# A change to a kernel

A Trainium2 kernel in Tile. Each change is traced through the code before it is run; then its result is given, and at the end why.

## The inputs

From the reference program:

~~~python
kernel_name = 'mk_adj_ffn_d1_adj_512_3b07e3'
def setup_inputs(seed: int = 0):
    np.random.seed(seed)
    _w = jnp.asarray
    def _rec_inputs():
        import jax
        import jax.numpy as jnp
        _gk = jax.random.key(seed)
        x = -0.0005207 + 1.001 * jax.random.normal(jax.random.fold_in(_gk, 1), (4096, 512), jnp.float32)
        _w = (1.0 + jnp.arange(4096, dtype=jnp.float32)) ** -0.5
        _w = _w / _w.mean()
        _pij = jnp.clip(0.00390625 * _w[:, None] * _w[None, :], 0.0, 1.0)
        _a = jax.random.uniform(jax.random.fold_in(_gk, 2), (4096, 4096)) < _pij
        _af = _a.astype(jnp.float32)
        adj = _af
        return x, adj
    x, adj = _rec_inputs()
    def _L0_gnn_setup():
        import jax, jax.numpy as jnp
        import numpy as np
        N = 4096
        INPUT_DIM = 512
        KEY_DIM = 64
        OUT_DIM = 512
        N_HEADS = 8
        IDENTITY_BIAS = 0.01
        MASK_VAL = 1e+16
        def _xavier(key, shape, gain=np.sqrt(2.0)):
            std = gain * np.sqrt(2.0 / (shape[-2] + shape[-1]))
            return jax.random.normal(key, shape, dtype=jnp.float32) * np.float32(std)
        key = jax.random.key(seed)
        kx, ka, kk, kq, kv, ko = jax.random.split(key, 6)
        node_matrix = jax.random.normal(kx, (N, INPUT_DIM), dtype=jnp.float32)
        adjacency_matrix = jax.random.bernoulli(ka, 0.01, (N, N)).astype(jnp.float32)
        Wks = _xavier(kk, (N_HEADS, INPUT_DIM, KEY_DIM))
        Wqs = _xavier(kq, (N_HEADS, INPUT_DIM, KEY_DIM))
        Wvs = _xavier(kv, (N_HEADS, INPUT_DIM, KEY_DIM))
        Wo = _xavier(ko, (N_HEADS, KEY_DIM, OUT_DIM))
        return {'node_matrix': node_matrix, 'adjacency_matrix': adjacency_matrix, 'Wks': Wks, 'Wqs': Wqs, 'Wvs': Wvs, 'Wo': Wo}
    _L0_gnn_all = _L0_gnn_setup()
    _L0_gnn_in = {k: v for k, v in _L0_gnn_all.items() if k in ('Wks', 'Wqs', 'Wvs', 'Wo', )}
    del _L0_gnn_all
    def _L0_ffn_setup():
        import jax, jax.numpy as jnp
        import numpy as np
        B, T, D = (4, 2048, 512)
        E, H, K = (8, 512, 2)
        key = jax.random.key(seed)
        ks = jax.random.split(key, 8)
        s_in = 1.0 / np.sqrt(D)
        s_h = 1.0 / np.sqrt(H)
        return {'x': jax.random.normal(ks[0], (B, T, D), dtype=jnp.float32), 'Wg': jax.random.uniform(ks[1], (D, E), jnp.float32, -s_in, s_in), 'bg': jax.random.uniform(ks[2], (E,), jnp.float32, -s_in, s_in), 'W1': jax.random.uniform(ks[3], (E, D, H), jnp.float32, -s_in, s_in), 'b1': jax.random.uniform(ks[4], (E, H), jnp.float32, -s_in, s_in), 'W2': jax.random.uniform(ks[5], (E, H, H), jnp.float32, -s_h, s_h), 'b2': jax.random.uniform(ks[6], (E, H), jnp.float32, -s_h, s_h)}
    _L0_ffn_all = _L0_ffn_setup()
    _L0_ffn_in = {k: v for k, v in _L0_ffn_all.items() if k in ('Wg', 'bg', 'W1', 'b1', 'W2', 'b2', )}
    del _L0_ffn_all
    return {
        "x": x,
        "adj": adj,
        "L0_gnn_Wks": _L0_gnn_in["Wks"],
        "L0_gnn_Wqs": _L0_gnn_in["Wqs"],
        "L0_gnn_Wvs": _L0_gnn_in["Wvs"],
        "L0_gnn_Wo": _L0_gnn_in["Wo"],
        "L0_ffn_Wg": _L0_ffn_in["Wg"],
        "L0_ffn_bg": _L0_ffn_in["bg"],
        "L0_ffn_W1": _L0_ffn_in["W1"],
        "L0_ffn_b1": _L0_ffn_in["b1"],
        "L0_ffn_W2": _L0_ffn_in["W2"],
        "L0_ffn_b2": _L0_ffn_in["b2"],
    }
~~~

## The kernel

This version passes the check below. Parts that the changes do not touch are left out, as marked.

~~~python
from contextlib import ExitStack
import concourse.bass as bass
import concourse.tile as tile
from concourse import mybir
from concourse.bass import ts
from concourse.masks import make_identity
from concourse._compat import with_exitstack
F32 = mybir.dt.float32
BF16 = mybir.dt.bfloat16
I32 = mybir.dt.int32
U16 = mybir.dt.uint16
AF = mybir.ActivationFunctionType
ALU = mybir.AluOpType
AX = mybir.AxisListType
PSUM = bass.MemoryType.PSUM
DRAM = bass.MemoryType.DRAM
P = 128
# ... lines 18 to 21 left out
ROOM = [
# ... lines 23 to 45 left out
):
    nc = tc.nc
    dram = ctx.enter_context(tc.tile_pool(name="dram", bufs=1, space=DRAM))
    flag_d = dram.tile([1, 1], I32, name="flag_d")
    fast(tc, dram, flag_d, x, adj, Wks, Wqs, Wvs, Wo, Wg, bg, W1, b1, W2, b2, out)
    with tc.tile_pool(name="flag", bufs=1) as fp:
# ... lines 52 to 62 left out
def _fast(ctx, tc, dram, flag_d, x, adj, Wks, Wqs, Wvs, Wo, Wg, bg, W1, b1, W2, b2, out):
    nc = tc.nc
    N, D = x.shape
    H, _, KD = Wks.shape
    E, _, HID = W1.shape
    DC = D // P
    HC = HID // P
    NT = N // P
    TB = 512
    TPB = TB // P
    NP = H * KD // P
    HD = H * KD
    NW = P // 16
    GL = 4
# ... lines 77 to 79 left out
    HALF = P // 2
    R = N + P
    NB = (2 * N + E * (P - 1)) // P
    W = D + 4
    ctx.enter_context(tc.manual_schedule())
    kv_d = dram.tile([N + 1, KVW], I32, name="kv_d")
    q_d = dram.tile([P, NP, N], F32, name="q_d")
    xs_d = dram.tile([E * R + P, W], F32, name="xs_d")
    const = ctx.enter_context(tc.tile_pool(name="const", bufs=1))
# ... lines 89 to 107 left out
    for i in range(NT):
        idx.append(const.tile([P, sum(ROOM[i])], I32, name=f"idx{i}"))
# ... lines 110 to 118 left out
    before = const.tile([P, E, E], F32, name="before")
# ... lines 120 to 126 left out
    def queue_lists(i, ohp, rp, psp, ptag):
        T = sum(ROOM[i])
        hold = {}
        def rows():
# ... lines 131 to 141 left out
            hold["ps"] = psp.tile([P, 2, T], F32, tag=ptag, name=f"pidx_{i}")
# ... lines 143 to 160 left out
        step = 8
# ... lines 162 to 165 left out
    def places(g, ind, lp, psp, ptag):
# ... lines 167 to 186 left out
        rank = lp.tile([P, GL, 3, NT], F32, tag="rank", name=f"rank_{g}")
# ... lines 188 to 204 left out
        place = lp.tile([P, GL, NT], F32, tag="place", name=f"place_{g}")
# ... lines 206 to 238 left out
    with ExitStack() as s1:
# ... lines 240 to 249 left out
        lp = s1.enter_context(tc.tile_pool(name="places", bufs=1))
# ... lines 251 to 264 left out
        work = s1.enter_context(tc.tile_pool(name="p1", bufs=2))
        block = s1.enter_context(tc.tile_pool(name="p1b", bufs=1))
        ps_t = s1.enter_context(tc.tile_pool(name="ps1t", bufs=1, space=PSUM))
        ps_m = s1.enter_context(tc.tile_pool(name="ps1m", bufs=3, space=PSUM))
# ... lines 269 to 329 left out
                xTs[b] = block.tile([P, DC, TB], F32, tag="xT", bufs=2, name=f"xT_{b}")
# ... lines 331 to 348 left out
        def keep_masks(i, pwd):
# ... lines 350 to 363 left out
            if i == NT // 2 - 1 or i == NT - 1:
                h0 = 0 if i < NT // 2 else NT // 2
# ... lines 366 to 372 left out
        LEAD = 4
        upto = [0] + [min(NT, -(-(i + 1) * NT // (NT - LEAD))) for i in range(NT)]
# ... lines 375 to 377 left out
        for i in range(NT):
# ... lines 379 to 381 left out
            while loaded < min(NT, upto[i + 1] + 2):
# ... lines 383 to 391 left out
            got = [(k, masks(k)) for k in range(upto[i], upto[i + 1])]
            run_jobs(4)
            for k, pwd in got:
                keep_masks(k, pwd)
            xT = xTs[b]
            pk = ps_m.tile([P, HD], F32, tag="mm", name=f"pk_{i}")
            pv = ps_m.tile([P, HD], F32, tag="mm", name=f"pv_{i}")
            for c in range(DC):
                nc.tensor.matmul(
                    pk, xT[:, c, ts(t, P)], w["k"][:, c, :], start=(c == 0), stop=(c == DC - 1)
                )
            for c in range(DC):
                nc.tensor.matmul(
                    pv, xT[:, c, ts(t, P)], w["v"][:, c, :], start=(c == 0), stop=(c == DC - 1)
# ... lines 406 to 408 left out
            kvr = work.tile([P, 2 * HD], F32, tag="kvr", name=f"kvr_{i}")
            nc.scalar.copy(kvr[:, :HD], pk)
            nc.vector.tensor_copy(kvr[:, HD:], pv)
            nc.sync.dma_start(out=kv_d[1 + i * P : 1 + (i + 1) * P, : 2 * HD], in_=kvr.bitcast(I32))
            run_jobs(3)
            if t == TPB - 1:
                qT = block.tile([P, NP, TB], F32, tag="qT", name=f"qT_{b}")
                for p in range(NP):
                    pq = ps_m.tile([P, TB], F32, tag="mm", name=f"pq_{b}_{p}")
                    for c in range(DC):
                        nc.tensor.matmul(
                            pq, w["q"][:, c, ts(p, P)], xT[:, c, :],
                            start=(c == 0), stop=(c == DC - 1),
                        )
                    nc.scalar.mul(qT[:, p, :], pq, KD ** -0.5)
                nc.sync.dma_start(out=q_d[:, :, ts(b, TB)], in_=qT)
        run_jobs(len(list_jobs))
    tail = ctx.enter_context(tc.tile_pool(name="tail", bufs=1))
    wff = ctx.enter_context(tc.tile_pool(name="wff", bufs=1))
    w1 = wff.tile([P, E, DC, HID], F32, name="w1")
    xs_ = {}
# ... lines 430 to 450 stand in the diff
            a_ = [("a", k) for k in range(ta)]
            b_ = [("b", ta + tm + k) for k in range(tb)]
            while a_ or b_:
                if a_:
                    order.append(a_.pop(0))
# ... lines 456 to 478 stand in the diff
        def gather(s):
            st = steps[s]
            g = kvp.tile([P, KVW], I32, tag="kv", name=f"kv_{s}")
            i = st["i"]
            if st["kind"] == "own":
                nc.sync.dma_start(
                    out=g[:, : 2 * HD], in_=kv_d[1 + i * P : 1 + (i + 1) * P, : 2 * HD]
                )
            else:
                nc.gpsimd.indirect_dma_start(
                    out=g, out_offset=None, in_=kv_d,
                    in_offset=bass.IndirectOffsetOnAxis(
                        ap=idx[i][:, st["at"] : st["at"] + 1], axis=0
                    ),
# ... lines 493 to 503 stand in the diff
            g, i = st["kv"], st["i"]
            pk = ps_k.tile([P, NP, P], F32, tag="k", name=f"pkT_{s}")
            for p in range(NP):
                nc.tensor.transpose(pk[:, p, :], g[:, ts(p, P)], ident)
            kT = step.tile([P, NP, P], F32, tag="kT", name=f"kT_{s}")
            nc.scalar.copy(kT, pk)
            st["kT"] = kT
            if st["kind"] == "own":
                wv, bv = own_words[:, i, :], bits
            else:
                wv = st["wv"][:, i * NW : (i + 1) * NW]
                bv = bits
                if st["kind"] == "a":
                    wv, bv = wv[:, : NW // 2], bits[:, : NW // 2]
                elif st["kind"] == "b":
                    wv, bv = wv[:, NW // 2 :], bits[:, NW // 2 :]
            nw = bv.shape[1]
            t = step.tile([P, NW, 16], U16, tag="t", bufs=4, name=f"t_{s}")
            nc.vector.tensor_tensor(
                t[:, :nw], wv.unsqueeze(2).to_broadcast([P, nw, 16]), bv, op=ALU.bitwise_and
            )
            st["t"] = t[:, :nw].rearrange("p w k -> p (w k)")
            if st["kind"] == "own":
                m = step.tile([P, P], F32, tag="m", bufs=2, name=f"m_{s}")
                nc.vector.scalar_tensor_tensor(
                    m, st["t"], 0.0, eye, op0=ALU.is_gt, op1=ALU.add
# ... lines 530 to 563 stand in the diff
                nc.vector.scalar_tensor_tensor(
# ... lines 565 to 606 stand in the diff
            [NT - 4, NT - 3], [NT - 2], [NT - 1]
        ]
        group_of = {i: g for g, m in enumerate(groups) for i in m}
        gst = {}
        def end_of(i, n):
            hold = {}
            def copy_o():
                o = mid.tile([P, NP, P], F32, tag="osb", name=f"osb_{i}")
                nc.scalar.copy(o, os_[i])
                hold["o"] = o
            def flip(k):
                pt = ps_m.tile([P, 4, P], F32, tag="m", name=f"paT_{i}_{k}")
                for h in range(4):
                    nc.tensor.transpose(pt[:, h, :], accs[i][:, 4 * k + h, :], ident)
                nc.vector.tensor_reduce(
                    sums[:, i, 4 * k : 4 * k + 4], pt, axis=AX.X, op=ALU.add
                )
            def spread():
# ... lines 625 to 631 stand in the diff
                for p in range(NP):
                    nc.tensor.transpose(pr[:, p, :], hold["rb"][:, ts(p, P)], ident)
                on = mid.tile([P, NP, P], F32, tag="on", name=f"on_{i}")
                nc.vector.tensor_mul(on, hold["o"], pr)
                hold["on"] = on
            def project(c):
                if c == 0:
                    hold["py"] = ps_m.tile([P, D], F32, tag="m", name=f"py_{i}")
                nc.tensor.matmul(
                    hold["py"], hold["on"][:, c, :], wo[:, c, :],
                    start=(c == 0), stop=(c == NP - 1),
                )
            def residual():
                g = group_of[i]
                m = groups[g]
                xi = xs_[i][:, :D]
                nc.vector.tensor_add(xi, xi, hold["py"])
                nc.sync.dma_start(out=out[ts(i, P), :], in_=xi)
                if g not in gst:
                    gst[g] = small.tile([P, 2, 4], F32, tag="mvg", name=f"mvg_{g}")
                k = m.index(i)
# ... lines 653 to 669 stand in the diff
            hold = {}
            def root():
                mv = gst[g]
                var = small.tile([P, 4], F32, tag="var", name=f"var_{g}")
                nc.vector.tensor_scalar_add(var[:, :G], mv[:, 1, :G], EPS)
                half = small.tile([P, 4], I32, tag="half", name=f"half_{g}")
                nc.vector.tensor_single_scalar(
                    half[:, :G], var[:, :G].bitcast(I32), 1, op=ALU.logical_shift_right
                )
                y = small.tile([P, 4], F32, tag="root", name=f"root_{g}")
                nc.vector.tensor_scalar(
                    y[:, :G].bitcast(I32), half[:, :G], -1.0, float(RSQRT_MAGIC),
                    op0=ALU.mult, op1=ALU.add,
                )
                nc.vector.tensor_scalar_mul(var[:, :G], var[:, :G], -0.5)
                for k in range(3):
                    t = small.tile([P, 4], F32, tag="rt", name=f"rt_{g}_{k}")
                    nc.vector.tensor_mul(t[:, :G], y[:, :G], y[:, :G])
                    nc.vector.tensor_mul(t[:, :G], t[:, :G], var[:, :G])
                    nc.vector.scalar_tensor_tensor(
                        y[:, :G], t[:, :G], 1.5, y[:, :G], op0=ALU.add, op1=ALU.mult
                    )
                hold["y"] = y
                hold["l"] = small.tile([P, 4, E], F32, tag="l", name=f"l_{g}")
            def norm(k):
                xi = xs_[m[k]]
                nc.vector.tensor_scalar(
                    xi[:, :D], xi[:, :D], gst[g][:, 0, k : k + 1], hold["y"][:, k : k + 1],
                    op0=ALU.subtract, op1=ALU.mult,
                )
                nc.gpsimd.iota(xi[:, D : D + 1].bitcast(I32), pattern=[[0, 1]],
                               base=m[k] * P, channel_multiplier=1)
            def flip(k):
                i = m[k]
# ... lines 704 to 710 stand in the diff
                i = m[k]
                pl = ps_m.tile([P, E], F32, tag="m", name=f"pl_{i}")
                for c in range(DC):
                    nc.tensor.matmul(
                        pl, hold["xT", k][:, c, :], wg[:, c, :],
                        start=(c == 0), stop=(c == DC - 1),
# ... lines 717 to 737 stand in the diff
                nc.vector.tensor_single_scalar(chosen[:, :G], r, 2.0, op=ALU.is_lt)
                upto = small_tile("upto", [5, E], BF16)
                nc.vector.tensor_copy(upto[:, 0], count)
# ... lines 741 to 772 stand in the diff
                nc.vector.reciprocal(w2_[:, 0, :G], more[:, :G])
                nc.vector.tensor_mul(w2_[:, 1, :G], less[:, :G], w2_[:, 0, :G])
                nc.vector.tensor_sub(w2_[:, 0, :G], w2_[:, 0, :G], w2_[:, 1, :G])
                for k in range(G):
                    xi = xs_[m[k]]
                    nc.vector.tensor_copy(xi[:, D + 1 : D + 2], slot[:, 0, k : k + 1])
                    nc.vector.tensor_copy(xi[:, D + 2 : D + 4], w2_[:, :, k])
            def scatter(k, j):
                nc.gpsimd.memset(tick, 0.0)
                s = nc.gpsimd.indirect_dma_start(
                    out=xs_d,
                    out_offset=bass.IndirectOffsetOnAxis(
                        ap=hold["slot"][:, j, k : k + 1], axis=0
                    ),
                    in_=xs_[m[k]], in_offset=None,
                )
                for t in scatters:
                    tc.declare_no_dep(s.ins, t.ins, reason="other rows")
                scatters.append(s)
            at(n, root)
# ... lines 793 to 806 stand in the diff
                    n += 1
        AHEAD = 8
        tick = small.tile([1, 1], F32, bufs=1, name="tick")
        wo = mid.tile([P, NP, D], F32, name="wo")
        nc.scalar.dma_start(
            out=wo, in_=Wo.rearrange("h k o -> (h k) o").rearrange("(c p) o -> p c o", p=P)
# ... lines 813 to 819 stand in the diff
            while issued < min(upto, S):
                st = steps[issued]
                if st["k"] == 0:
                    if st["i"] == 0:
                        load_q(0)
                    if st["i"] + 1 < NT:
                        load_q(st["i"] + 1)
                gather(issued)
                issued += 1
# ... lines 829 to 835 stand in the diff
        turn_upto(3)
# ... lines 837 to 856 stand in the diff
                for e in range(E):
                    nc.scalar.dma_start(
                        out=w2[:, e], in_=W2[e].rearrange("(c p) f -> p c f", p=P)
                    )
            n += 1
        pn = ps_m.tile([P, E], F32, tag="m", name="pn")
        nc.tensor.matmul(pn, ones, count, start=True, stop=True)
        number = tail.tile([P, E], F32, name="number")
        nc.vector.tensor_copy(number, pn)
        fl = tail.tile([P, NT, H], F32, name="fl")
        nc.vector.tensor_single_scalar(fl, sums, SUM_MIN, op=ALU.is_ge)
        nc.vector.scalar_tensor_tensor(
# ... lines 869 to 871 left out
        nc.vector.tensor_reduce(
            fine[:, 0:1], fl.rearrange("p t h -> p (t h)"), axis=AX.X, op=ALU.min
        )
        nc.vector.tensor_reduce(fine[:, 1:2], over, axis=AX.X, op=ALU.max)
# ... lines 876 to 880 left out
        bad_i = tail.tile([1, 1], I32, name="bad_i")
        nc.vector.tensor_single_scalar(bad_i, pb[:1], 0.5, op=ALU.is_gt)
        nc.sync.dma_start(out=flag_d, in_=bad_i)
        full = tail.tile([P, NT], F32, name="full")
        nc.gpsimd.iota(full, pattern=[[P, NT]], base=0, channel_multiplier=0,
                       allow_small_or_imprecise_dtypes=True)
        more = tail.tile([P, E, NT], F32, name="more")
        nc.vector.tensor_tensor(
            more, number.unsqueeze(2).to_broadcast([P, E, NT]),
            full.unsqueeze(1).to_broadcast([P, E, NT]), op=ALU.is_gt,
        )
        tiles_e = tail.tile([P, E], F32, name="tiles_e")
        nc.vector.tensor_reduce(tiles_e, more, axis=AX.X, op=ALU.add)
        none = tail.tile([P, E], F32, name="none")
        nc.vector.memset(none, 0.0)
        upto = tail.tile([P, E], F32, name="upto_e")
        nc.vector.tensor_tensor_scan(
            upto, tiles_e, none, initial=0.0, op0=ALU.add, op1=ALU.add
# ... lines 899 to 903 left out
        nc.vector.tensor_tensor(
            past, nth.unsqueeze(2).to_broadcast([P, NB, E]),
            upto.unsqueeze(1).to_broadcast([P, NB, E]), op=ALU.is_ge,
        )
        expert = tail.tile([P, NB], F32, name="expert")
        nc.vector.tensor_reduce(expert, past, axis=AX.X, op=ALU.add)
        nc.vector.tensor_mul(past, past, tiles_e.unsqueeze(1).to_broadcast([P, NB, E]))
        first = tail.tile([P, NB], F32, name="first")
        nc.vector.tensor_reduce(first, past, axis=AX.X, op=ALU.add)
# ... lines 913 to 930 left out
    for e in range(E):
        last = nc.values_load(
# ... lines 933 to 939 left out
    with ExitStack() as s4:
        work = s4.enter_context(tc.tile_pool(name="p4", bufs=2))
# ... lines 942 to 944 left out
        ps_t = s4.enter_context(tc.tile_pool(name="ps_t", bufs=2, space=PSUM))
# ... lines 946 to 961 left out
        def turn(b):
# ... lines 963 to 965 left out
            xT = work.tile([P, DC, P], F32, tag="xT", name=f"xT4_{b}")
# ... lines 967 to 1027 left out
def general(ctx, tc, x, adj, Wks, Wqs, Wvs, Wo, Wg, bg, W1, b1, W2, b2, out):
    nc = tc.nc
    N, D = x.shape
    H, _, KD = Wks.shape
    E, _, HID = W1.shape
    DC = D // P
    HC = HID // P
    NT = N // P
    TB = 512
    NTB = N // TB
    TPB = TB // P
    NP = H * KD // P
# ... lines 1040 to 1043 left out
    const = ctx.enter_context(tc.tile_pool(name="const", bufs=1))
    dram = ctx.enter_context(tc.tile_pool(name="dram", bufs=1, space=DRAM))
# ... lines 1046 to 1070 left out
    with tc.tile_pool(name="kv", bufs=1) as kv:
        kT = kv.tile([P, NP, N], F32, name="kT")
        v = kv.tile([P, NT, H * KD], F32, name="v")
        with tc.tile_pool(name="wqkv", bufs=1) as wp, tc.tile_pool(
            name="p1", bufs=3
        ) as work, tc.tile_pool(name="p1b", bufs=2) as block, tc.tile_pool(
            name="ps1t", bufs=2, space=PSUM
        ) as ps_t, tc.tile_pool(name="ps1", bufs=4, space=PSUM) as ps:
# ... lines 1079 to 1086 left out
            for b in range(NTB):
                xT = block.tile([P, DC, TB], F32, tag="xT", name=f"xT_{b}")
# ... lines 1089 to 1119 left out
        with tc.tile_pool(name="wo", bufs=1) as wop, tc.tile_pool(
            name="adj", bufs=NQ + 1
        ) as adjp, tc.tile_pool(name="sc", bufs=2 * NQ) as scp, tc.tile_pool(
            name="pT", bufs=3
        ) as pTp, tc.tile_pool(name="p2", bufs=2) as work, tc.tile_pool(
            name="p2o", bufs=1
        ) as single, tc.tile_pool(name="small", bufs=3) as small, tc.tile_pool(
            name="ps_s", bufs=2, space=PSUM
        ) as ps_s, tc.tile_pool(name="ps_t", bufs=2, space=PSUM) as ps_t, tc.tile_pool(
            name="ps_o", bufs=1, space=PSUM
        ) as ps_o, tc.tile_pool(name="ps_e", bufs=1, space=PSUM) as ps_e:
# ... lines 1131 to 1154 left out
            def scores(i, h):
                pr, r0 = divmod(h * KD, P)
                if h == 0:
                    rinv[i] = work.tile([P, H], F32, tag="rinv", name=f"rinv_{i}")
                s, top = [], None
                for j in range(NQ):
                    pss = ps_s.tile([P, QW], F32, tag="s", name=f"ps_{i}_{h}_{j}")
                    for m in range(QW // 512):
                        nc.tensor.matmul(
                            pss[:, ts(m, 512)],
                            q_in[i][r0 : r0 + KD, pr, :],
                            kT[r0 : r0 + KD, pr, j * QW + m * 512 : j * QW + (m + 1) * 512],
                            start=True, stop=True,
                        )
                    sj = scp.tile([P, QW], F32, tag="s", name=f"s_{i}_{h}_{j}")
                    new = small.tile([P, 1], F32, tag=f"top{j}", name=f"top_{i}_{h}_{j}")
                    nc.vector.tensor_tensor_reduce(
                        out=sj, in0=pss, in1=bias[i][j], scale=1.0,
                        scalar=-3.0e38 if top is None else top,
                        op0=ALU.add, op1=ALU.max, accum_out=new,
                    )
                    top = new
                    s.append(sj)
                neg = small.tile([P, 1], F32, tag="neg", name=f"neg_{i}_{h}")
                nc.vector.tensor_scalar_mul(neg, top, -1.0)
                sums = small.tile([P, NQ], F32, tag="sums", name=f"sums_{i}_{h}")
                for j in range(NQ):
                    nc.scalar.activation(
                        s[j], s[j], AF.Exp, bias=neg, accum_out=sums[:, j : j + 1]
                    )
                total = small.tile([P, 1], F32, tag="total", name=f"total_{i}_{h}")
                nc.vector.reduce_sum(total, sums, axis=AX.X)
                nc.vector.reciprocal(rinv[i][:, h : h + 1], total)
                return s
            def values(i, h, s):
                if h == 0:
                    po[i] = ps_o.tile([P, H, KD], F32, tag="o", name=f"po_{i}")
                def flip(g):
                    pt = ps_t.tile([P, GT, P], F32, tag="t", name=f"pt_{i}_{h}_{g}")
                    for k in range(GT):
                        j, c = divmod((g * GT + k) * P, QW)
                        nc.tensor.transpose(pt[:, k, :], s[j][:, c : c + P], ident)
                    sT = pTp.tile([P, GT, P], F32, tag="sT", name=f"sT_{i}_{h}_{g}")
                    if g % 2:
                        nc.scalar.copy(sT, pt)
                    else:
                        nc.vector.tensor_copy(sT, pt)
                    return sT
                sT = flip(0)
                for g in range(NG):
                    nxt = flip(g + 1) if g + 1 < NG else None
                    for k in range(GT):
                        m = g * GT + k
                        nc.tensor.matmul(
                            po[i][:, h, :], sT[:, k, :], v[:, m, ts(h, KD)],
                            start=(m == 0), stop=(m == NT - 1),
                        )
                    sT = nxt
# ... lines 1213 to 1218 left out
            def project(i, o):
                xt = x_in.pop(i)
                pt = ps_e.tile([P, NP, P], F32, tag="e", name=f"poT_{i}")
                for c in range(NP):
                    nc.tensor.transpose(pt[:, c, :], o[:, ts(c, P)], ident)
                oT = single.tile([P, NP, P], F32, tag="oT", name=f"oT_{i}")
                nc.scalar.copy(oT, pt)
                py = ps_e.tile([P, D], F32, tag="e", name=f"py_{i}")
                for c in range(NP):
                    nc.tensor.matmul(
                        py, oT[:, c, :], wo[:, c, :], start=(c == 0), stop=(c == NP - 1)
                    )
                nc.vector.tensor_add(xt, xt, py)
                nc.gpsimd.dma_start(out=out[ts(i, P), :], in_=xt)
# ... lines 1233 to 1236 left out
            for n, (i, h) in enumerate(items):
                if h == 1 and i + 1 < NT:
                    load(i + 1)
                ahead = scores(*items[n + 1]) if n + 1 < len(items) else None
# ... lines 1241 to 1250 left out
    W = D + 2
    xs_d = dram.tile([E * R + P, W], F32, name="xs_d")
    with tc.tile_pool(name="wffn", bufs=1) as wp, tc.tile_pool(name="route", bufs=1) as rp:
# ... lines 1254 to 1273 left out
        before = rp.tile([P, E, E], F32, name="before")
# ... lines 1275 to 1286 left out
        with tc.tile_pool(name="p3", bufs=3) as work, tc.tile_pool(
            name="p3s", bufs=3
        ) as small, tc.tile_pool(name="ps3t", bufs=2, space=PSUM) as ps_t, tc.tile_pool(
            name="ps3", bufs=2, space=PSUM
        ) as ps, tc.tile_pool(name="ps3p", bufs=2, space=PSUM) as ps_p:
            for i in range(NT):
# ... lines 1293 to 1300 left out
                xT = work.tile([P, DC, P], F32, tag="xT", name=f"x2T_{i}")
                transposed(ps_t, xT, xn, f"b{i}")
                pl = ps.tile([P, E], F32, tag="l", name=f"pl_{i}")
# ... lines 1304 to 1309 left out
                own = l.unsqueeze(2).to_broadcast([P, E, E])
                other = l.unsqueeze(1).to_broadcast([P, E, E])
                ahead = small.tile([P, E, E], F32, tag="ahead", name=f"ahead_{i}")
                nc.vector.tensor_tensor(ahead, other, own, op=ALU.is_gt)
                same = small.tile([P, E, E], F32, tag="same", name=f"same_{i}")
# ... lines 1315 to 1317 left out
                rank = small.tile([P, E], F32, tag="rank", name=f"rank_{i}")
                nc.vector.tensor_reduce(rank, ahead, axis=AX.X, op=ALU.add)
                chosen = small.tile([P, E], BF16, tag="chosen", name=f"chosen_{i}")
                nc.vector.tensor_single_scalar(chosen, rank, 2.0, op=ALU.is_lt)
                pp = ps_p.tile([P, E], F32, tag="p", name=f"pp_{i}")
# ... lines 1323 to 1325 left out
                place = small.tile([P, E], F32, tag="place", name=f"place_{i}")
                nc.vector.tensor_add(place, pp, start_e)
                top = small.tile([P, 2], F32, tag="top", name=f"top_{i}")
                slot = small.tile([P, 2], F32, tag="slot", name=f"slot_{i}")
                for k in range(2):
                    is_k = small.tile([P, E], F32, tag=f"is{k}", name=f"is{k}_{i}")
                    nc.vector.tensor_single_scalar(is_k, rank, float(k), op=ALU.is_equal)
                    got = small.tile([P, E], F32, tag=f"got{k}", name=f"got{k}_{i}")
# ... lines 1334 to 1337 left out
                    got = small.tile([P, E], F32, tag=f"at{k}", name=f"at{k}_{i}")
# ... lines 1339 to 1342 left out
                slot_i = small.tile([P, 2], I32, tag="slot_i", name=f"slot_i_{i}")
                nc.vector.tensor_copy(slot_i, slot)
                less = small.tile([P, 1], F32, tag="less", name=f"less_{i}")
# ... lines 1346 to 1363 left out
            full = rp.tile([P, NT], F32, name="full")
# ... lines 1365 to 1375 left out
            upto = rp.tile([P, E], F32, name="upto")
            nc.vector.tensor_tensor_scan(
                upto, tiles_e, none, initial=0.0, op0=ALU.add, op1=ALU.add
# ... lines 1379 to 1406 left out
        for e in range(E):
            last = nc.values_load(
# ... lines 1409 to 1415 left out
        with tc.tile_pool(name="p4", bufs=2) as work, tc.tile_pool(
            name="ps_x", bufs=2, space=PSUM
        ) as ps_x, tc.tile_pool(name="ps_h", bufs=2, space=PSUM) as ps_h, tc.tile_pool(
            name="ps_t", bufs=2, space=PSUM
        ) as ps_t, tc.tile_pool(name="ps_y", bufs=2, space=PSUM) as ps_y:
# ... lines 1421 to 1436 left out
            def turn(b):
                xT = work.tile([P, DC, P], F32, tag="xT", name=f"xT4_{b}")
# ... lines 1439 to 1495 left out
def kernel(**inputs):
# ... lines 1497 to 1503 left out
    for name in _INS:
        a = _np.ascontiguousarray(inputs[name])
        arrays[f"in_{name}_dram"] = a
        args.append(
            nc.dram_tensor(
# ... lines 1509 to 1511 left out
    for i, (shape, dtype) in enumerate(_OUTS):
        dt = _mybir.dt.from_np(_np.dtype(dtype))
        args.append(nc.dram_tensor(f"out_{i}_dram", shape, dt, kind="ExternalOutput").ap())
# ... lines 1515 to 1518 left out
~~~

## The check

Each version is built for the chip and then run in the instruction-level simulator with its race detector on. The run must end, and the outputs must be finite and agree with the reference within bounds. A version can fail by a data race, a semaphore race, a deadlock, NaN or inf, wrong values, a read of memory that it has not written, or a refusal by the build. The simulator fills memory that was never written with NaN and refuses most reads of bytes that still belong to an earlier tile. Tile gives a tile its slot at its first write; tiles of one tag take their slots in the order in which the code first writes them, while other ready work may be reordered; a deadlock over slots is found when the kernel is built. The race detector takes semaphore waits and drains, with what follows from them, as order. Queue order serves between TensorE's matmuls and transposes, except in the row-tile case below; on another engine it does not order a compute instruction's write after an earlier compute instruction's read, whatever the distance. It also counts as data races, when nothing orders them, two engines on one PSUM bank and 32-partition quadrant, reads included; two matmuls from different row tiles of one tiling mode into one bank and quadrant; and two Pool instructions in which different Q7 cores both read or both write the same 16 partitions, the cores being counted from each operand's start partition. A wait on an engine's compute instruction covers its earlier compute instructions. Most reads of SBUF or PSUM bytes last written under another tensor's name are refused, padding included.

## Change 1, to the kernel above

~~~diff
--- before.py
+++ after.py
@@ -430,21 +430,16 @@
     scatters = []
     with ExitStack() as s2:
         ps_m = s2.enter_context(tc.tile_pool(name="ps_m", bufs=2, space=PSUM))
-        ps_o = s2.enter_context(tc.tile_pool(name="ps_o", bufs=2, space=PSUM))
-        small = s2.enter_context(tc.tile_pool(name="small", bufs=2, side="right"))
+        ps_o = s2.enter_context(tc.tile_pool(name="ps_o", bufs=1, space=PSUM))
+        small = s2.enter_context(tc.tile_pool(name="small", bufs=3, side="right"))
         mid = s2.enter_context(tc.tile_pool(name="mid", bufs=1, side="right"))
         s3 = ExitStack()
-        ps_s = s3.enter_context(tc.tile_pool(name="ps_s", bufs=3, space=PSUM))
+        ps_s = s3.enter_context(tc.tile_pool(name="ps_s", bufs=2, space=PSUM))
         ps_k = s3.enter_context(tc.tile_pool(name="ps_k", bufs=1, space=PSUM))
         kvp = s3.enter_context(tc.tile_pool(name="kvp", bufs=9))
         step = s3.enter_context(tc.tile_pool(name="step", bufs=3))
         qp = s3.enter_context(tc.tile_pool(name="qp", bufs=1))
-        NQB = 3
-        qzs = [qp.tile([P, NP, 2, P], F32, name=f"qz{k}") for k in range(NQB)]
-        for q in qzs:
-            nc.gpsimd.memset(q[:KD, :, 1], 0.0)
-            nc.gpsimd.memset(q[KD:, :, 0], 0.0)
-        steps, units = [], []
+        steps = []
         for i in range(NT):
             ta, tm, tb = ROOM[i]
             order = [("own", None)] + [("mid", ta + k) for k in range(tm)]
@@ -456,23 +451,7 @@
                 if b_:
                     order.append(b_.pop(0))
             for k, (kind, at) in enumerate(order):
-                s = len(steps)
                 steps.append(dict(i=i, kind=kind, at=at, k=k, last=k == len(order) - 1))
-                for u in range(2 if kind in ("own", "mid") else 1):
-                    units.append((s, u))
-        first_unit, last_unit = {}, {}
-        for n, (s, u) in enumerate(units):
-            first_unit.setdefault(steps[s]["i"], n)
-            last_unit[steps[s]["i"]] = n
-        last_of = {}
-        for s, st in enumerate(steps):
-            if st["kind"] in ("own", "mid"):
-                last_of[st["i"], 0] = last_of[st["i"], 1] = s
-            else:
-                last_of[st["i"], 0 if st["kind"] == "a" else 1] = s
-        unit_at = {}
-        for n, (s, u) in enumerate(units):
-            unit_at.setdefault(s, n)
         later = {}
         def at(n, job):
             later.setdefault(n, []).append(job)
@@ -493,11 +472,12 @@
                 )
             st["kv"] = g.bitcast(F32)
             st["wv"] = g[:, 2 * HD :].bitcast(U16)
+        qs = {}
         def load_q(i):
-            q = qzs[i % NQB]
-            nc.sync.dma_start(out=q[:KD, :, 0], in_=q_d[:KD, :, ts(i, P)])
-            nc.sync.dma_start(out=q[KD:, :, 1], in_=q_d[KD:, :, ts(i, P)])
-            xs_[i] = mid.tile([P, W], F32, tag="x", bufs=8, name=f"x_{i}")
+            qs[i] = qp.tile([P, NP, P], F32, tag="q", bufs=3, name=f"q_{i}")
+            nc.sync.dma_start(out=qs[i], in_=q_d[:, :, ts(i, P)])
+        def load_xi(i):
+            xs_[i] = mid.tile([P, W], F32, tag="x", bufs=9, name=f"x_{i}")
             nc.sync.dma_start(out=xs_[i][:, :D], in_=x[ts(i, P), :])
         def turn(s):
             st = steps[s]
@@ -530,34 +510,37 @@
                 )
                 st["m"] = m
         accs, os_ = {}, {}
-        def scores(n):
-            s, u = units[n]
+        def scores(s):
             st = steps[s]
             i, kind = st["i"], st["kind"]
-            qz = qzs[i % NQB]
-            ps = ps_s.tile([P, HD], F32, tag="s", name=f"ps_{n}")
+            q, kT = qs[i], st["kT"]
             full = kind in ("own", "mid")
+            nq = P if full else HALF
+            h0 = HALF if kind == "b" else 0
+            ps = ps_s.tile([P, 2, HD], F32, tag="s", name=f"ps_{s}")
+            for p in range(NP):
+                for r in range(2):
+                    for c in range(2):
+                        nc.tensor.matmul(
+                            ps[c * HALF : (c + 1) * HALF, r, p * nq : (p + 1) * nq],
+                            kT[r * KD : (r + 1) * KD, p, c * HALF : (c + 1) * HALF],
+                            q[r * KD : (r + 1) * KD, p, h0 : h0 + nq],
+                            start=True, stop=True,
+                        )
+            e = step.tile([P, H, P], F32, tag="e", bufs=2, name=f"e_{s}")
+            pr = step.tile([P, H, P], F32, tag="pr", bufs=4, name=f"pr_{s}")
+            shape = [P, H, nq]
             if full:
-                for k in range(2):
-                    p = 2 * u + k
-                    nc.tensor.matmul(
-                        ps[:, k * 2 * P : (k + 1) * 2 * P], st["kT"][:, p, :],
-                        qz[:, p].rearrange("p a q -> p (a q)"), start=True, stop=True,
-                    )
+                e3, p3 = e, pr
+                nc.scalar.activation(
+                    e.rearrange("p h q -> p (h q)"), ps.rearrange("p r f -> p (r f)"), AF.Exp
+                )
             else:
-                h0 = 0 if kind == "a" else HALF
-                for p in range(NP):
-                    nc.tensor.matmul(
-                        ps[:, p * P : (p + 1) * P], st["kT"][:, p, :],
-                        qz[:, p, :, h0 : h0 + HALF], start=True, stop=True,
-                    )
-            e = step.tile([P, HD], F32, tag="e", bufs=2, name=f"e_{n}")
-            nc.scalar.activation(e, ps, AF.Exp)
-            pr = step.tile([P, HD], F32, tag="pr", bufs=4, name=f"pr_{n}")
-            nq = P if full else HALF
-            nh = HD // nq
-            shape = [P, nh, nq]
-            e3, p3 = e.rearrange("p (h q) -> p h q", q=nq), pr.rearrange("p (h q) -> p h q", q=nq)
+                e3 = e.rearrange("p h q -> p (h q)")[:, :HD].rearrange("p (h q) -> p h q", q=nq)
+                p3 = pr.rearrange("p h q -> p (h q)")[:, :HD].rearrange("p (h q) -> p h q", q=nq)
+                nc.scalar.activation(
+                    e3.rearrange("p (r a) q -> p r (a q)", r=2), ps[:, :, : HD // 2], AF.Exp
+                )
             if kind == "own":
                 nc.vector.tensor_mul(p3, e3, st["m"].unsqueeze(1).to_broadcast(shape))
             else:
@@ -565,42 +548,32 @@
                     p3, st["t"].unsqueeze(1).to_broadcast(shape), 0.0, e3,
                     op0=ALU.is_gt, op1=ALU.mult,
                 )
-            st.setdefault("pr", {})[u] = pr
+            st["pr"] = p3
             if kind == "own":
-                if u == 0:
-                    accs[i] = mid.tile([P, H, P], F32, tag="acc", bufs=2, name=f"acc_{i}")
+                accs[i] = mid.tile([P, H, P], F32, tag="acc", bufs=2, name=f"acc_{i}")
                 return
             acc = accs[i]
             if st["k"] == 1:
-                nc.vector.tensor_add(
-                    acc[:, 4 * u : 4 * u + 4],
-                    p3, steps[s - 1]["pr"][u].rearrange("p (h q) -> p h q", q=nq),
-                )
+                nc.vector.tensor_add(acc, p3, steps[s - 1]["pr"])
             elif full:
-                nc.vector.tensor_add(acc[:, 4 * u : 4 * u + 4], acc[:, 4 * u : 4 * u + 4], p3)
+                nc.vector.tensor_add(acc, acc, p3)
             else:
-                h0 = 0 if kind == "a" else HALF
-                nc.vector.tensor_add(
-                    acc[:, :, h0 : h0 + HALF], acc[:, :, h0 : h0 + HALF], p3
-                )
-        def values(n):
-            s, u = units[n]
+                nc.gpsimd.tensor_add(acc[:, :, h0 : h0 + HALF], acc[:, :, h0 : h0 + HALF], p3)
+        def values(s):
             st = steps[s]
             i, kind = st["i"], st["kind"]
             full = kind in ("own", "mid")
-            if kind == "own" and u == 0:
+            if kind == "own":
                 os_[i] = ps_o.tile([P, NP, P], F32, tag="o", name=f"o_{i}")
-            o, g, pr = os_[i], st["kv"], st["pr"][u]
+            o, g, p3 = os_[i], st["kv"], st["pr"]
             nq = P if full else HALF
             h0 = HALF if kind == "b" else 0
-            heads = range(4 * u, 4 * u + 4) if full else range(H)
-            for k, h in enumerate(heads):
+            for h in range(H):
                 p, hd = divmod(h, 2)
                 nc.tensor.matmul(
                     o[hd * KD : (hd + 1) * KD, p, h0 : h0 + nq],
-                    g[:, HD + h * KD : HD + (h + 1) * KD],
-                    pr[:, k * nq : (k + 1) * nq],
-                    start=(kind == "own" and u == 0 and p == 0), stop=st["last"],
+                    g[:, HD + h * KD : HD + (h + 1) * KD], p3[:, hd * NP + p, :],
+                    start=(kind == "own" and p == 0), stop=st["last"],
                     skip_group_check=True,
                 )
         groups = [list(range(g, g + 4)) for g in range(0, NT - 4, 4)] + [
@@ -625,7 +598,11 @@
                 r = small.tile([P, H], F32, tag="rinv", name=f"rinv_{i}")
                 nc.vector.reciprocal(r, sums[:, i, :])
                 rb = mid.tile([P, H, KD], F32, tag="rb", bufs=1, name=f"rb_{i}")
-                nc.scalar.copy(rb, r.unsqueeze(2).to_broadcast([P, H, KD]))
+                nc.scalar.copy(
+                    rb.rearrange("q (p r) k -> q p r k", r=2),
+                    r.rearrange("q (r p) -> q p r", r=2).unsqueeze(3)
+                    .to_broadcast([P, NP, 2, KD]),
+                )
                 hold["rb"] = rb.rearrange("p h k -> p (h k)")
             def scale():
                 pr = ps_m.tile([P, NP, P], F32, tag="m", name=f"prT_{i}")
@@ -653,17 +630,17 @@
                 stats = small.tile([P, nc.vector.BN_STATS_DIM], F32, tag="stats", name=f"sb_{i}")
                 nc.vector.bn_stats(stats, xi)
                 nc.vector.bn_aggr(gst[g][:, :, k], stats)
-            at(n + 1, copy_o)
+            copy_o()
             at(n + 1, lambda: flip(0))
             at(n + 2, lambda: flip(1))
-            at(n + 2, spread)
-            at(n + 4, scale)
+            at(n + 3, spread)
+            at(n + 5, scale)
             for c in range(NP):
-                at(n + 6 + c, lambda c=c: project(c))
-            at(n + 6 + NP - 1, residual)
+                at(n + 7 + c, lambda c=c: project(c))
+            at(n + 7 + NP - 1, residual)
             g = group_of[i]
             if i == groups[g][-1]:
-                route(g, n + 6 + NP)
+                route(g, n + 7 + NP)
         def route(g, n):
             m = groups[g]
             G = len(m)
@@ -704,7 +681,7 @@
                 pt = ps_m.tile([P, DC, P], F32, tag="m", name=f"px_{i}")
                 for c in range(DC):
                     nc.tensor.transpose(pt[:, c, :], xs_[i][:, ts(c, P)], ident)
-                xT = mid.tile([P, DC, P], F32, tag="x2T", name=f"x2T_{i}")
+                xT = mid.tile([P, DC, P], F32, tag="x2T", bufs=2, name=f"x2T_{i}")
                 nc.scalar.copy(xT, pt)
                 hold["xT", k] = xT
             def gate(k):
@@ -717,21 +694,20 @@
                     )
                 nc.vector.tensor_add(hold["l"][:, k, :], pl, bg_sb)
             def small_tile(name, shape, dt=F32):
-                return small.tile([P] + shape, dt, tag=name, bufs=1, name=f"{name}_{g}")
-            def rank():
-                for k in range(G):
-                    l = hold["l"][:, k]
-                    own = l.unsqueeze(2).to_broadcast([P, E, E])
-                    other = l.unsqueeze(1).to_broadcast([P, E, E])
-                    ahead = small.tile([P, E, E], F32, tag="ahead", name=f"ahead_{g}_{k}")
-                    nc.vector.tensor_tensor(ahead, other, own, op=ALU.is_gt)
-                    same = small.tile([P, E, E], F32, tag="same", name=f"same_{g}_{k}")
-                    nc.vector.tensor_tensor(same, other, own, op=ALU.is_equal)
-                    nc.vector.tensor_mul(same, same, before)
-                    nc.vector.tensor_add(ahead, ahead, same)
-                    if k == 0:
-                        hold["rank"] = small_tile("rank", [4, E])
-                    nc.vector.tensor_reduce(hold["rank"][:, k], ahead, axis=AX.X, op=ALU.add)
+                return small.tile([P] + shape, dt, tag=name, bufs=3, name=f"{name}_{g}")
+            def rank(k):
+                l = hold["l"][:, k]
+                own = l.unsqueeze(2).to_broadcast([P, E, E])
+                other = l.unsqueeze(1).to_broadcast([P, E, E])
+                ahead = small.tile([P, E, E], F32, tag="ahead", name=f"ahead_{g}_{k}")
+                nc.vector.tensor_tensor(ahead, other, own, op=ALU.is_gt)
+                same = small.tile([P, E, E], F32, tag="same", name=f"same_{g}_{k}")
+                nc.vector.tensor_tensor(same, other, own, op=ALU.is_equal)
+                nc.vector.tensor_mul(same, same, before)
+                nc.vector.tensor_add(ahead, ahead, same)
+                if k == 0:
+                    hold["rank"] = small_tile("rank", [4, E])
+                nc.vector.tensor_reduce(hold["rank"][:, k], ahead, axis=AX.X, op=ALU.add)
             def place():
                 r = hold["rank"][:, :G]
                 chosen = small_tile("chosen", [4, E], BF16)
@@ -741,32 +717,44 @@
                 for k in range(G):
                     nc.vector.tensor_add(upto[:, k + 1], upto[:, k], chosen[:, k])
                 nc.vector.tensor_copy(count, upto[:, G])
+                hold["chosen"], hold["upto"] = chosen, upto
+            def number_places():
+                chosen, upto = hold["chosen"], hold["upto"]
                 pp = ps_m.tile([P, 4, E], F32, tag="m", name=f"pp_{g}")
                 nc.tensor.matmul(pp[:, :G], below, chosen[:, :G], start=True, stop=False)
                 nc.tensor.matmul(pp[:, :G], ones, upto[:, :G], start=False, stop=True)
                 pl = small_tile("place", [4, E])
+                hold["pp"], hold["pl"] = pp, pl
+            def keep_places():
+                pp, pl = hold["pp"], hold["pl"]
                 nc.vector.tensor_add(
                     pl[:, :G], pp[:, :G], start_e.unsqueeze(1).to_broadcast([P, G, E])
                 )
                 hold["place"] = pl
-            def pick():
+            def pick(j):
                 r, l, pl = hold["rank"][:, :G], hold["l"][:, :G], hold["place"][:, :G]
-                top = small_tile("top", [2, 4])
-                slot = small_tile("slot", [2, 4])
-                for j in range(2):
-                    is_j = small_tile(f"is{j}", [4, E])
-                    nc.vector.tensor_single_scalar(is_j[:, :G], r, float(j), op=ALU.is_equal)
-                    got = small_tile(f"got{j}", [4, E])
-                    nc.vector.tensor_mul(got[:, :G], is_j[:, :G], l)
-                    nc.vector.tensor_reduce(top[:, j, :G], got[:, :G], axis=AX.X, op=ALU.add)
-                    nc.vector.tensor_mul(is_j[:, :G], is_j[:, :G], pl)
-                    nc.vector.tensor_reduce(slot[:, j, :G], is_j[:, :G], axis=AX.X, op=ALU.add)
-                slot_i = small.tile([P, 2, 4], I32, tag="slot_i", bufs=2, name=f"slot_i_{g}")
-                nc.vector.tensor_copy(slot_i[:, :, :G], slot[:, :, :G])
-                hold["slot"] = slot_i
+                if j == 0:
+                    hold["top"], hold["sl"] = small_tile("top", [2, 4]), small_tile("slot", [2, 4])
+                    hold["slot"] = small.tile(
+                        [P, 2, 4], I32, tag="slot_i", bufs=3, name=f"slot_i_{g}"
+                    )
+                top, slot = hold["top"], hold["sl"]
+                is_j = small_tile(f"is{j}", [4, E])
+                nc.vector.tensor_single_scalar(is_j[:, :G], r, float(j), op=ALU.is_equal)
+                got = small_tile(f"got{j}", [4, E])
+                nc.vector.tensor_mul(got[:, :G], is_j[:, :G], l)
+                nc.vector.tensor_reduce(top[:, j, :G], got[:, :G], axis=AX.X, op=ALU.add)
+                nc.vector.tensor_mul(is_j[:, :G], is_j[:, :G], pl)
+                nc.vector.tensor_reduce(slot[:, j, :G], is_j[:, :G], axis=AX.X, op=ALU.add)
+                nc.vector.tensor_copy(hold["slot"][:, j, :G], slot[:, j, :G])
+            def weigh():
+                top = hold["top"]
                 less = small_tile("less", [4])
                 nc.vector.tensor_sub(less[:, :G], top[:, 1, :G], top[:, 0, :G])
                 nc.scalar.activation(less[:, :G], less[:, :G], AF.Exp)
+                hold["less"] = less
+            def finish():
+                less, slot = hold["less"], hold["sl"]
                 more = small_tile("more", [4])
                 nc.vector.tensor_scalar_add(more[:, :G], less[:, :G], 1.0)
                 w2_ = small_tile("w2_", [2, 4])
@@ -793,14 +781,19 @@
             n += 1
             for k in range(G):
                 at(n, lambda k=k: norm(k))
-                at(n + 1, lambda k=k: flip(k))
-                at(n + 3, lambda k=k: gate(k))
+                at(n + 2, lambda k=k: flip(k))
+                at(n + 4, lambda k=k: gate(k))
+                at(n + 5, lambda k=k: rank(k))
                 n += 1
-            n += 4
-            at(n, rank)
-            at(n + 1, place)
-            at(n + 3, pick)
-            n += 4
+            n += 5
+            at(n, place)
+            at(n + 2, number_places)
+            at(n + 3, keep_places)
+            at(n + 4, lambda: pick(0))
+            at(n + 5, lambda: pick(1))
+            at(n + 6, weigh)
+            at(n + 8, finish)
+            n += 9
             for k in range(G):
                 for j in range(2):
                     at(n, lambda k=k, j=j: scatter(k, j))
@@ -813,7 +806,7 @@
         )
         for e in range(E):
             nc.scalar.dma_start(out=w1[:, e], in_=W1[e].rearrange("(c p) f -> p c f", p=P))
-        U, S = len(units), len(steps)
+        S = len(steps)
         issued = 0
         def issue(upto):
             nonlocal issued
@@ -829,7 +822,7 @@
         turned = 0
         def turn_upto(n):
             nonlocal turned
-            while turned < S and unit_at[turned] <= n:
+            while turned < min(S, n + 1):
                 turn(turned)
                 turned += 1
         issue(AHEAD)
@@ -837,20 +830,21 @@
         scores(0)
         scores(1)
         n = 0
-        while n < U or any(k >= n for k in later):
-            if n + 2 < U:
+        while n < S or any(k >= n for k in later):
+            if n + 2 < S:
                 scores(n + 2)
-            if n < U:
+            if n < S:
                 values(n)
-                s, u = units[n]
-                if n == last_unit[steps[s]["i"]]:
-                    end_of(steps[s]["i"], n)
+                if steps[n]["k"] == 3:
+                    load_xi(steps[n]["i"])
+                if steps[n]["last"]:
+                    end_of(steps[n]["i"], n)
             for job in later.pop(n, []):
                 job()
-            if n < U:
-                issue(units[n][0] + AHEAD)
+            if n < S:
+                issue(n + 1 + AHEAD)
                 turn_upto(n + 4)
-            if n == U:
+            if n == S:
                 s3.close()
                 w2p = ctx.enter_context(tc.tile_pool(name="w2p", bufs=1))
                 w2 = w2p.tile([P, E, HC, D], F32, name="w2")
~~~

### Trace

1. The hunks in order.
 - Pools: `ps_o` goes from 2 buffers to 1, `ps_s` from 3 to 2, `small` from 2 to 3. The zero-padded `qzs` and the `units` tables go.
 - `load_q` fills one `q` tile (tag "q", 3 buffers). `load_xi` is split off, with "x" at 9 buffers.
 - `scores(s)`: `ps` becomes `[P, 2, HD]`, written by 64-row by 64-column matmuls. `e` and `pr` become `[P, H, P]`, and half-step sums move to `nc.gpsimd.tensor_add`.
 - `values(s)` handles all 8 heads with head order `hd * NP + p`; `spread` permutes to match.
 - `end_of` calls `copy_o()` at once, and the later jobs move. "x2T" gets 2 buffers, `rank` is per k, and `place`/`pick` are split.
 - The main loop counts steps instead of units.

2. PSUM total. "m" takes 2 × 1 bank. "o" takes 1. `ps` is 2 × 512 × 4 = 4096 bytes, so 2 slots × 2 banks = 4. `pk` takes 1. The sum is 8 of 8 banks, which fits.

3. Do the score matmuls put two row tiles into one bank? Row tile r comes from `kT[r * KD : (r + 1) * KD, ...]`, and the output is `ps[c * HALF : ..., r, ...]`. HD × 4 = 2048 bytes, so r picks the bank: row tile 0 writes only bank 0 of the slot, row tile 64 only bank 1. The c halves are partitions 0-63 and 64-127, which are different quadrants. Slot reuse keeps r with its bank. `kT` and `q` both start at partition 0 or 64, as the row tile needs. The Trainium skill's PSUM page forbids different row tiles in one bank at the same time, and here they write different banks, so this closes.

4. Does `start=True` on every p destroy a neighbour? It clears bits, not data, and each output column of a partition half receives one matmul only. In `values`, start is set for p = 0 with h = 0 and h = 1, which write quadrants 0-1 and 2-3 of the bank. Later p find clear bits and overwrite, and later steps add. Nothing is lost.

5. Layout. Full step: ps offset r·512 + p·128 becomes head r·4 + p. Half step: `ps[:, :, : HD // 2]` gives r·256 + p·64, flattened to the same head order with nq = 64. `values` reads `p3[:, hd * NP + p, :]`, the same index. `sums` is in (r p) order. `spread` maps it by `"q (r p) -> q p r"` into `rb` viewed as `"q (p r) k -> q p r k"`, both [128, 4, 2, 64]. The later test of `sums` is one minimum over all heads, so order does not matter there. Values agree.

6. Uninitialised reads. `qs[i]` is filled on all 128 partitions by one DMA, and the halves of `pr` read are the halves written. `xs_[i]` is loaded at trip k = 3, before `residual` at end + 10. Every tile needs at least four steps; `ROOM` is left out. The check on `hold` keys holds: `rank` makes "rank" at k = 0, `place` follows the last `rank` by a trip, and `pick(0)` makes "top" before `pick(1)`.

7. Pool add: `acc` and `p3` are both SBUF and `h0` is now set at the top. Each core works on its own 16 partitions in both adds. Tile supplies the semaphores to the DVE writer and PE readers.

8. `ps_o` with one slot: trip e runs the last `values`, then `copy_o()`. Trip e + 1 writes the next `o`. The read comes first in program order.

9. The `o` copy, tag "osb", one slot: read by `scale` at e + 5, rewritten at e + L for a tile of L steps. With L at least 6 the read comes first in program order. With mean edge chance 0.0039 and the smallest weight about 0.5, the last tiles have roughly 800 distinct columns per 128 rows, so about 7 gathers plus own, L near 8. The exact figures are in `ROOM`, left out.

10. "m" has two slots. `py` is held from e′ + 7 to e′ + 10, and `pp` now from `number_places` to `keep_places` a trip later. For G = 4 that is e + 23 to e + 24. Both are held only if e′ − e lies in 13..17. A third "m" tile there needs an end e″ with e″ + 1, + 2 or + 5 at 23 or 24. With L = 8: e′ = e + 16, e″ = e + 24, whose first flip is at 25. With L = 13: e″ = e + 26. L = 7 would collide (e″ = 21, flip at 23), but the estimate is above that. For the last group of two at L = 8, `pp` is at 21-22 while `py` is at 15-18 and 23-26, and for the groups of one `pp` is at 20-21, so they are disjoint.

11. Other rotations. `kv`: after `values(n)`, `issue(n + 9)` leaves steps n+1..n+8 live, 8 of 9. `pr`: n..n+2 live, 3 of 4. "q": tiles i−1, i, i+1, 3 of 3. "x": `x_i` is scattered by about e + 37, while its slot is wanted five tiles later, past e + 40.

12. `kT` has 3 slots. `turn_upto(3)` with `turned < min(S, n + 1)` turns steps 0..3 before `scores(0)`, where the old unit count gave at most three. Is the fourth a deadlock? The ACT copy of `kT_3` waits for the PE reads of `kT_0` in `scores(0)`. PE does its transposes for step 3 once the `kT_2` copy has freed `pk`, then reaches `scores(0)`, which needs only `kT_0`, `qs[0]` and a free `ps`. None of these waits on `kT_3`. The exp of step 0 sits behind that copy on ACT, and PE does not need it for these matmuls. The wait graph has no cycle, provided later ready work is placed while the slot waits; `manual_schedule` itself is not shown to deny that. Afterwards only n+3 and n+4 are live.

13. SBUF: `e` and `pr` add 12 KiB, "x" and "x2T" about 4 KiB, `small` a few; `qp` gives back 6 KiB. The total cannot be formed from the printed lines.

14. Weighing. The riskiest new access is the fourth `kT` write before `scores(0)`. It closes because the PE reads that free its slot depend on nothing behind it. Next come the two-slot "m" timings, which hold for the estimated step counts. Row tiles, layout and initialisation all close. The forecast is a pass, with a slot deadlock as the main alternative.

Verdict before the run: it passes the check (chance of passing: 60 in 100).

### Result

The version passed the check. It also gave the right result on a Trainium2 chip.

## Why change 1 passed

A near version deadlocked:

~~~text
DeadlockException: Deadlock detected!
Tile x_16_17527 (needed by I-17528, InstDMACopy from kernel.py::480) is waiting for a slot of tag 'x' of pool 'mid' (bufs=8); all of that tag's slots are held by x_10_13903, x_11_14604, x_12_15226, x_13_15806, x_14_16362, x_15_16923, x_8_12664, x_9_13306.
If the tiles on a line above must be live at the same time, raise bufs= for their tag or give some of them another tag.
  line 1506, in kernel: with _tile.TileContext(nc) as tc:
~~~

From that version to this one:

~~~diff
--- before.py
+++ after.py
@@ -432,5 +432,5 @@
         ps_m = s2.enter_context(tc.tile_pool(name="ps_m", bufs=2, space=PSUM))
         ps_o = s2.enter_context(tc.tile_pool(name="ps_o", bufs=1, space=PSUM))
-        small = s2.enter_context(tc.tile_pool(name="small", bufs=2, side="right"))
+        small = s2.enter_context(tc.tile_pool(name="small", bufs=3, side="right"))
         mid = s2.enter_context(tc.tile_pool(name="mid", bufs=1, side="right"))
         s3 = ExitStack()
@@ -477,5 +477,6 @@
             qs[i] = qp.tile([P, NP, P], F32, tag="q", bufs=3, name=f"q_{i}")
             nc.sync.dma_start(out=qs[i], in_=q_d[:, :, ts(i, P)])
-            xs_[i] = mid.tile([P, W], F32, tag="x", bufs=8, name=f"x_{i}")
+        def load_xi(i):
+            xs_[i] = mid.tile([P, W], F32, tag="x", bufs=9, name=f"x_{i}")
             nc.sync.dma_start(out=xs_[i][:, :D], in_=x[ts(i, P), :])
         def turn(s):
@@ -681,5 +682,5 @@
                 for c in range(DC):
                     nc.tensor.transpose(pt[:, c, :], xs_[i][:, ts(c, P)], ident)
-                xT = mid.tile([P, DC, P], F32, tag="x2T", name=f"x2T_{i}")
+                xT = mid.tile([P, DC, P], F32, tag="x2T", bufs=2, name=f"x2T_{i}")
                 nc.scalar.copy(xT, pt)
                 hold["xT", k] = xT
@@ -694,5 +695,5 @@
                 nc.vector.tensor_add(hold["l"][:, k, :], pl, bg_sb)
             def small_tile(name, shape, dt=F32):
-                return small.tile([P] + shape, dt, tag=name, bufs=1, name=f"{name}_{g}")
+                return small.tile([P] + shape, dt, tag=name, bufs=3, name=f"{name}_{g}")
             def rank(k):
                 l = hold["l"][:, k]
@@ -736,5 +737,5 @@
                     hold["top"], hold["sl"] = small_tile("top", [2, 4]), small_tile("slot", [2, 4])
                     hold["slot"] = small.tile(
-                        [P, 2, 4], I32, tag="slot_i", bufs=2, name=f"slot_i_{g}"
+                        [P, 2, 4], I32, tag="slot_i", bufs=3, name=f"slot_i_{g}"
                     )
                 top, slot = hold["top"], hold["sl"]
@@ -835,4 +836,6 @@
             if n < S:
                 values(n)
+                if steps[n]["k"] == 3:
+                    load_xi(steps[n]["i"])
                 if steps[n]["last"]:
                     end_of(steps[n]["i"], n)
~~~

The place that could most easily break is the life of `xs_[i]`. A tile is loaded early and its last reader is `scatter`, which now comes later because the jobs after `end_of` were spread out: `pick`, `weigh` and `finish` take their own trips, and the scatters start after `n += 9`.

In the near version `load_q` allocated "x" with `bufs=8`, and `load_q` runs from the loop in `issue`, just before `gather`: a tile and eight steps ahead of the tile's first `values`, since `issue(n + 1 + AHEAD)` reaches step n + 8. The message shows the outcome: `x_16` waits while `x_8` to `x_15`, two whole groups of four, hold all eight slots. The load of `x_16` was placed before the work that frees `x_8`; the exact closing edge of the cycle is not printed.

Here `if steps[n]["k"] == 3:` followed by `load_xi(steps[n]["i"])` puts the first write inside the tile's own trips, after `values(n)`, and `bufs=9` adds a slot. `residual` still reads `xs_[i]` only at end + 10, so the load stays ahead of its reader. The near diff also raises the `small` pool, "x2T", `small_tile` and "slot_i"; the message names only "x", and which of the edits suffices alone is not run. The rule, that a tile waits for a slot of its tag, comes from the message.

The trace in hindsight. The forecast was right. Step 11 decided it, naming "x" with the slot "wanted five tiles later, past e + 40". At the L = 8 it uses, and with e the end of a group's last tile, the scatters of a group of four run from e + 30 to e + 37, those of its first tile at e + 30 and e + 31. The slot of that first tile is written again by the tile nine later, at k = 3, which is e + 44: five whole tiles after e and then four trips. So the step's "five tiles later, past e + 40" holds when it is counted from the group's end. Counted from the first tile's own end, the same trips are + 55 for its last scatter and + 68 for the load. Step 13's "add 12 KiB" holds: `e` 2 × 2 KiB plus `pr` 4 × 2 KiB. Steps 9 and 10 rest on left-out `ROOM` and an estimated L, step 12 partly on unseen scheduler behaviour, and step 13 left the space total open. The pass settles those for the build and simulator, and the chip run gave right values.

To carry over. When a change spreads a pipeline's later jobs over more trips, compare, for each rotating tag, the trip of the tile's last reader with the trip at which its slot is first written again, counting any prefetch lead.
